# A change to a kernel

A Trainium2 kernel in raw Bass. Each change is traced through the code before it is run; then its result is given, and at the end why.

## The inputs

From the reference program:

~~~python
kernel_name = 'mk_flamingo_gated_d4_seqx_r8_41e615'
~~~

The reference program's inputs, by name, type and shape:

~~~text
x: float32 [4, 256, 256]
ctx_1024: float32 [4, 256, 128]
fside_BxSx2_0: float32 [4, 256, 2]
fside_BxS2xS2_0: float32 [4, 256, 256]
g_xattn: float32 [4]
g_ffn: float32 [4]
L0_xattn_in_proj_w: float32 [256, 128]
L0_xattn_conv_w: float32 [256, 4]
L0_xattn_conv_b: float32 [256]
L0_xattn_x_proj_w: float32 [40, 256]
L0_xattn_dt_proj_w: float32 [256, 8]
L0_xattn_dt_proj_b: float32 [256]
L0_xattn_A_log: float32 [256, 16]
L0_xattn_D: float32 [256]
L0_ffn_A: float32 [8, 64, 256]
L0_ffn_B: float32 [8, 256, 64]
L0_ffn_Wr: float32 [8, 256]
L0_ffn_br: float32 [8]
L1_xattn_Wq: float32 [256, 2048]
L1_xattn_Wk: float32 [128, 2048]
L1_xattn_Wv: float32 [128, 2048]
L1_xattn_Wo: float32 [2048, 256]
L1_xattn_gq: float32 [128]
L1_xattn_gk: float32 [128]
L1_ffn_w_gate: float32 [1024, 256]
L1_ffn_w_up: float32 [1024, 256]
L1_ffn_w_down: float32 [256, 1024]
L2_xattn_Wq: float32 [256, 256]
L2_xattn_Wkv: float32 [128, 512]
L2_xattn_Wout: float32 [256, 256]
L2_xattn_bout: float32 [256]
L2_ffn_gate_w: float32 [8, 256]
L2_ffn_w_up: float32 [8, 1024, 256]
L2_ffn_w_down: float32 [8, 256, 512]
L3_ffn_gate_w: float32 [256, 768]
L3_ffn_up_w: float32 [256, 768]
L3_ffn_down_w: float32 [768, 256]
L3_ffn_gate_scale: float32 [768]
L3_ffn_up_scale: float32 [768]
L3_ffn_down_scale: float32 [256]
~~~

## The kernel

This version passes the check below. Parts that the changes do not touch are left out, as marked.

~~~python
from contextlib import ExitStack
import numpy as np
import concourse.bass as bass
from concourse import mybir
ALU = mybir.AluOpType
ACT = mybir.ActivationFunctionType
AX = mybir.AxisListType
F32 = mybir.dt.float32
BF16 = mybir.dt.bfloat16
F16 = mybir.dt.float16
P = 128
NB, SEQ, DM = 4, 256, 256
NT = NB * SEQ // P
NTOK = NB * SEQ
DC = DM // P
CTX = 128
HALF = 512
LN_EPS = 1e-5
ROUND = 1.5 * 2.0 ** 23
# ... lines 20 to 29 left out
class Core:
    def __init__(self, nc, ctx, dram):
        self.nc, self.dram = nc, dram
        sb = lambda name, shape, dt=F32: ctx.enter_context(nc.sbuf_tensor(name, shape, dt))
        self.X = sb("X", [P, NT, DM])
# ... lines 35 to 37 left out
        self.meanvar = sb("meanvar", [P, NT, 2])
        self.rstd = sb("rstd", [P, NT])
        self.ident = sb("ident", [P, P])
        self.identh = sb("identh", [P, P], BF16)
        self.ones = sb("ones", [P, P])
        self.eps = sb("eps", [P, 1])
        self.gates = sb("gates", [P, 8])
        self.bank = ctx.enter_context(nc.psum_tensor("bank", [P, 8, HALF], F32))
        self.past = []
# ... lines 47 to 52 stand in the diff
        self.low_bias, self.low_rank8 = sb("low_bias", [P, 8]), sb("low_rank8", [P, 8])
        self.low_select = sb("low_select", [8, HALF], BF16)
        self.low_in = self.nc.alloc_semaphore(name="low_in")
    def hold_ternary(self, ctx):
        sb = lambda name, shape, dt=F32: ctx.enter_context(self.nc.sbuf_tensor(name, shape, dt))
# ... lines 58 to 60 left out
        sb = lambda name, shape, dt=F32: ctx.enter_context(self.nc.sbuf_tensor(name, shape, dt))
# ... lines 62 to 71 left out
        sb = lambda name, shape, dt=F32: ctx.enter_context(self.nc.sbuf_tensor(name, shape, dt))
        self.wup, self.wdn = sb("wup", [P, 8, DC * 2 * HALF]), sb("wdn", [P, 8, HALF // P * DM])
    def hold_rounded(self, ctx):
        sb = lambda name, shape, dt=F32: ctx.enter_context(self.nc.sbuf_tensor(name, shape, dt))
# ... lines 76 to 83 left out
class Stage:
    def __init__(self, core, name):
        self.core, self.nc, self.name = core, core.nc, name
        self.semaphores = []
    def __enter__(self):
        self.stack = ExitStack()
        self.stack.__enter__()
        self.stats_done = self.sem("stats_done")
        self.aggr_done = self.sem("aggr_done")
        self.root_done = self.sem("root_done")
        self.rstd_done = self.sem("rstd_done")
# ... lines 95 to 101 left out
    def sb(self, name, shape, dt=F32):
        return self.stack.enter_context(self.nc.sbuf_tensor(f"{self.name}_{name}", shape, dt))
    def sem(self, name):
        self.semaphores.append(self.nc.alloc_semaphore(name=f"{self.name}_{name}"))
        return self.semaphores[-1]
    def look_ahead(self):
        self.ahead_stats, self.ahead_aggr, self.ahead_root = (self.sem(n) for n in ("ahead_stats", "ahead_aggr", "ahead_root"))
    def ahead_stats_of(self, dve, tiles):
        c = self.core
        for t in tiles:
            dve.bn_stats(c.stats[:, t, :], c.X[:, t, :]).then_inc(self.ahead_stats, 1)
    def ahead_aggr_of(self, dve, tiles):
        c = self.core
# ... lines 115 to 123 stand in the diff
    def ahead_reciprocal(self, dve, h):
        cols = slice(h * NT // 2, (h + 1) * NT // 2)
        dve.wait_ge(self.ahead_root, h + 1)
        dve.reciprocal(self.core.rstd[:, cols], self.core.rstd[:, cols])
    def normalise_vector(self, dve):
        c = self.core
        for t in range(NT):
            dve.tensor_scalar(c.xn[:, t, :], c.X[:, t, :], c.meanvar[:, t, 0:1], c.rstd[:, t:t + 1],
                              ALU.subtract, ALU.mult).then_inc(self.xn_ready, 1)
    def norm_vector(self, dve, complete=None):
        c = self.core
        halves = [range(h * NT // 2, (h + 1) * NT // 2) for h in range(2)]
        for h, tiles in enumerate(halves):
            if complete is not None:
                complete(h)
            for t in tiles:
                dve.bn_stats(c.stats[:, t, :], c.X[:, t, :]).then_inc(self.stats_done, 1)
            for t in tiles:
                dve.wait_ge(self.stats_done, t + 1)
                dve.bn_aggr(c.meanvar[:, t, :], c.stats[:, t, :]).then_inc(self.aggr_done, 1)
        for h, tiles in enumerate(halves):
            cols = slice(tiles[0], tiles[-1] + 1)
            dve.wait_ge(self.root_done, h + 1)
            dve.reciprocal(c.rstd[:, cols], c.rstd[:, cols]).then_inc(self.rstd_done, 1)
            dve.wait_ge(self.rstd_done, h + 1)
            for t in tiles:
                dve.tensor_scalar(c.xn[:, t, :], c.X[:, t, :], c.meanvar[:, t, 0:1], c.rstd[:, t:t + 1],
                                  ALU.subtract, ALU.mult).then_inc(self.xn_ready, 1)
# ... lines 152 to 159 left out
    def norm_root_half(self, act, h):
        c = self.core
        cols = slice(h * NT // 2, (h + 1) * NT // 2)
        act.wait_ge(self.aggr_done, (h + 1) * NT // 2)
        act.activation(c.rstd[:, cols], c.meanvar[:, cols, 1], ACT.Sqrt, bias=c.eps[:, 0:1]).then_inc(self.root_done, 1)
    def norm_root(self, act):
        for h in range(2):
            self.norm_root_half(act, h)
    def norm_bring(self, act):
        c = self.core
        for h in range(2):
            act.wait_ge(self.turned, 4 * (h + 1))
            for k in range(DC):
                act.copy(c.xnT[:, k, h * HALF:(h + 1) * HALF], c.bank[:, 2 * k + h, :]).then_inc(self.xnT_ready, 1)
    def norm_scalar(self, act):
        self.norm_root(act)
        self.norm_bring(act)
# ... lines 177 to 185 left out
def stage_ssm(core):
    nc, d = core.nc, core.dram
    NS, TAPS, DR = 16, 4, 8
    CC = 2
# ... lines 190 to 196 left out
    with core.stage("ssm") as s:
        s.look_ahead()
        w_in, ctxT = s.sb("w_in", [P, CC * P]), s.sb("ctxT", [P, NTOK])
# ... lines 200 to 229 left out
        S = {n: s.sem(n) for n in names}
        b_in = [s.sem(f"b_in{r}") for r in range(NROW)]
        bank = core.bank
        gate = core.gates[:, 0:1]
        DT_BANK = (0, 6)
        two = lambda a: a.rearrange("p (h n) -> p h n", h=2)
# ... lines 236 to 245 left out
        with nc.Block() as block:
            @block.sync
            def _(sp):
                sp.dma_start(w_in[:, :], d["l0x_in"]).then_inc(S["in_s"], 16)
                sp.dma_start(ctxT[:, :], d["ctxT"]).then_inc(S["in_s"], 16)
# ... lines 251 to 261 left out
                sp.dma_start(core.low_select[:, :].rearrange("p (e r) -> p e r", e=8),
# ... lines 263 to 268 stand in the diff
                sp.wait_ge(S["rows_ready"], 1)
# ... lines 270 to 505 left out
            def _(dve):
                steps = [0]
                def chain(ins):
                    steps[0] += 1
                    ins.then_inc(S["step"], 1)
# ... lines 511 to 516 stand in the diff
                    raw = bank[:, 2 * k:2 * k + 2, :].rearrange("p h (b n) -> p (h b) n", b=2)
                    for back in range(1, TAPS):
                        j = TAPS - 1 - back
                        late = out[:, :, back:SEQ]
                        ins = dve.scalar_tensor_tensor(late, raw[:, :, 0:SEQ - back], conv_w[:, k, j:j + 1], late, ALU.mult, ALU.add)
                        if back < TAPS - 1:
                            chain(ins)
                    ins.then_inc(S["conv_done"], 1)
                dve.wait_ge(S["x_s"], 16)
                for t in range(NT):
                    dve.bn_stats(core.stats[:, t, :], core.X[:, t, :]).then_inc(s.stats_done, 1)
                for t in range(NT):
                    dve.wait_ge(s.stats_done, t + 1)
                    dve.bn_aggr(core.meanvar[:, t, :], core.stats[:, t, :]).then_inc(s.aggr_done, 1)
# ... lines 531 to 533 left out
                for t in range(BY_POOL):
                    dve.tensor_scalar(core.xn[:, t, :], core.X[:, t, :], core.meanvar[:, t, 0:1], core.rstd[:, t:t + 1],
                                      ALU.subtract, ALU.mult).then_inc(S["z_normal"], 1)
# ... lines 537 to 619 left out
def stage_lora_moe(core):
    nc, d = core.nc, core.dram
    NE, RANK = 8, 64
    ER = NE * RANK
    JC = ER // P
    with core.stage("lora") as s:
        wA, wB, wR, bias, rank8 = core.low_A, core.low_B, core.low_R, core.low_bias, core.low_rank8
# ... lines 627 to 637 left out
        TINY = 2.0 ** -60
        EXPONENT = 0x7F800000
# ... lines 640 to 643 left out
        core.vo_in = s.sem("vo_in")
        half_in = [s.sem(f"half_in{i}") for i in range(4)]
        weighed, sized, rooted, half_ready, sizes_clear, sizes_out = (s.sem(n) for n in (
            "weighed", "sized", "rooted", "half_ready", "sizes_clear", "sizes_out"))
# ... lines 648 to 653 stand in the diff
        bank = core.bank
        lgp = bank[:, 4, 0:2 * P].rearrange("p (h j r) -> p j h r", h=2, j=4)[:, :, :, 0:NE]
        gate = core.gates[:, 4:5]
        with nc.Block() as block:
            @block.sync
            def _(sp):
# ... lines 660 to 663 left out
                sp.dma_start(core.ctxT_in, d["ctxT"]).then_inc(half_in[1], 16)
# ... lines 665 to 671 left out
            def _(pe):
# ... lines 673 to 679 left out
                last.then_inc(l_summed, 1)
# ... lines 681 to 686 stand in the diff
                    last.then_inc(h_done, 1)
# ... lines 688 to 693 left out
                def out(t):
                    pe.wait_ge(masked, 4 * (t // 4) + 4)
                    if t >= 2:
                        pe.wait_ge(added, t - 1)
# ... lines 698 to 702 left out
                pe.wait_ge(l_brought, 1)
# ... lines 704 to 709 stand in the diff
                for t in range(NT):
# ... lines 711 to 724 left out
                pe.matmul(bank[:, 6, 0:3], core.ones[:, :], rowsum[:, :], start=True, stop=True).then_inc(sums_out, 1)
                for t in range(2, NT):
                    if t == 5:
                        pe.wait_ge(weighed, 7)
                        pe.matmul(bank[:, 5, 0:12], core.ones[:, :], sizes[:, :], start=True, stop=True).then_inc(sizes_out, 1)
                    out(t)
            @block.scalar
            def _(act):
                junk = core.wvo[:, :, :].rearrange("p h n -> p (h n)")
                wk_flat, ctxT_flat = core.wk_half[:, 0, :, :].rearrange("p h n -> p (h n)"), core.ctxT_half[:, 0, :]
                def weigh(src, kind, k):
                    cols = slice(k * NTOK, (k + 1) * NTOK)
                    act.wait_ge(sizes_clear, 1)
                    await_count(act, weighed, (0, 2, 3)[kind] + k)
                    act.activation(junk[:, cols], src[:, cols], ACT.Square, scale=2.0 ** -20,
                                   accum_out=sizes[:, 4 * kind + k:4 * kind + k + 1]).then_inc(weighed, 1)
                def high(halves, src, kind, k):
                    cols = slice(k * NTOK, (k + 1) * NTOK)
                    act.activation(halves[:, cols], src[:, cols], ACT.Copy, scale=core.half_scale[:, kind:kind + 1])
                s.norm_bring(act)
                act.wait_ge(l_summed, 1)
# ... lines 746 to 751 stand in the diff
# ... lines 752 to 768 left out
                act.activation(core.half_power[:, :], size[:, :], ACT.Sqrt, scale=2.0 ** 40).then_inc(rooted, 1)
# ... lines 770 to 779 left out
            def _(dve):
                links = [0]
                def chain(ins):
                    links[0] += 1
                    ins.then_inc(chained, 1)
                    dve.wait_ge(chained, links[0])
# ... lines 786 to 791 stand in the diff
                                        bias[:, :].unsqueeze(1).unsqueeze(1).to_broadcast([P, NT // 2, 2, NE]), ALU.add))
                chain(dve.tensor_reduce(m1[:, :], lg[:, :, :], AX.X, ALU.max))
                dve.tensor_tensor(lg[:, :, :], lg[:, :, :], wide(m1[:, :]), ALU.subtract).then_inc(shifted, 1)
                dve.wait_ge(exps, 1)
                dve.tensor_reduce(total[:, :], e8[:, :, :], AX.X, ALU.add)
                chain(dve.tensor_reduce(emax[:, :], e8[:, :, :], AX.X, ALU.max))
# ... lines 798 to 800 left out
# ... lines 801 to 806 stand in the diff
                    dve.scalar_tensor_tensor(core.X[:, t, :], bank[:, O_BANK[t % 2], 0:DM], weight[:, t:t + 1], core.X[:, t, :],
                                             ALU.mult, ALU.add).then_inc(added, 1)
                def half_scales():
                    power, scale = core.half_power[:, :], core.half_scale[:, :]
# ... lines 811 to 819 left out
                def bounded(i):
# ... lines 821 to 827 left out
                def row_sum(i):
                    dve.wait_ge(raw_in[i], 16)
                    dve.tensor_reduce(rowsum[:, i:i + 1], raw[i][:, :], AX.X, ALU.add, apply_absolute_value=True).then_inc(sums, 1)
# ... lines 831 to 861 left out
def stage_attention_16(core):
    nc, d = core.nc, core.dram
    NH, HD = 16, 128
    LN_SCALE = -0.5 * float(np.log(HD))
    P_SCALE = 2.0 ** 12
    TINY = 2.0 ** -100
    EXPONENT = 0x7F800000
    with core.stage("a16") as s:
        keys, wvo, wk, ctxT, c_half = core.keys, core.wvo, core.wk_half, core.ctxT_half, core.c_half
# ... lines 871 to 876 left out
        wq_in, wq = s.sb("wq_in", [P, 2, DC * HD]), s.sb("wq", [P, 2, 2, DC * HD], F16)
# ... lines 878 to 885 left out
        bias = s.sb("bias", [P, 2, 2])
# ... lines 887 to 891 left out
        in_s, consts = s.sem("in_s"), s.sem("consts")
        wq_loaded = [s.sem(f"wq_loaded{k}") for k in range(2)]
        names = ("backs", "wq_hi", "wq_split", "xn_hi", "xn_split", "c_hi", "c_split", "wk_split", "vo_topped", "vo_sum", "vo_step", "vo_scaled", "vo_hi_ready", "vo_split",
                 "gain_done", "k_done", "k_squared", "k_brought", "k_sums", "k_logs", "k_rows", "k_spread", "key_ready", "vo_done", "vo_ready",
# ... lines 896 to 901 stand in the diff
# ... lines 902 to 911 left out
        with nc.Block() as block:
            @block.sync
            def _(sp):
# ... lines 915 to 917 left out
                sp.dma_start(gains[:, :], d["l1x_gains"]).then_inc(in_s, 16)
# ... lines 919 to 1119 left out
            def _(act):
# ... lines 1121 to 1191 left out
                def exps(n, p, j):
# ... lines 1193 to 1197 left out
                    for q in range(2):
                        last = act.activation(prob[:, j, q, :], bank[:, 2 + j, q * SEQ:(q + 1) * SEQ], ACT.Exp,
                                              scale=q_factor[:, p, 2 * j + q:2 * j + q + 1],
                                              bias=bias[:, j, q:q + 1], accum_out=total[:, j, q:q + 1])
# ... lines 1202 to 1237 left out
                unit(2 * NH - 1, 1, True, False)
# ... lines 1239 to 1244 stand in the diff
                pool.memset(pick[:, :], 0.0).then_inc(consts, 1)
# ... lines 1246 to 1256 left out
                def key_square(n):
                    cols = slice(n % 2 * HALF, (n % 2 + 1) * HALF)
# ... lines 1259 to 1289 left out
            def _(dve):
# ... lines 1291 to 1293 left out
                def vo_tops_of(k):
                    dve.wait_ge(S["vo_ready"], 2 * k + 2)
                    dve.tensor_reduce(vo_tops[:, k:k + 1], quarter(wvo_flat, k), AX.X, ALU.max,
                                      apply_absolute_value=True).then_inc(S["vo_step"], 1)
# ... lines 1298 to 1309 left out
                def xn_low(i):
                    h, c = i // DC, i % DC
                    dve.wait_ge(S["xn_hi"], i + 1)
                    cols = slice(h * HALF, (h + 1) * HALF)
# ... lines 1314 to 1454 left out
                        unit(2 * i + p, p)
# ... lines 1456 to 1465 stand in the diff
    FC = FF // P
# ... lines 1467 to 1469 left out
    with core.stage("bit") as s:
# ... lines 1471 to 1487 left out
        consts, step = s.sem("consts"), s.sem("step")
# ... lines 1489 to 1492 left out
        negated = s.sem("negated")
# ... lines 1494 to 1499 stand in the diff
        XQ_BANK = (5, 7)
        with nc.Block() as block:
# ... lines 1502 to 1506 left out
            def _(pe):
# ... lines 1508 to 1577 left out
                for t in (NT - 2, NT - 1):
                    turn_fq(t)
# ... lines 1580 to 1586 stand in the diff
                    act.copy(xqT[:, :, t * P:(t + 1) * P], half_bf(XQ_BANK[t % 2])[:, 0:DC * P].rearrange("p (c n) -> p c n", c=DC)
# ... lines 1588 to 1618 left out
                for n in range(2 * NT):
# ... lines 1620 to 1627 left out
                    if n % 2 == 1 and n >= 5:
# ... lines 1629 to 1634 stand in the diff
                pool.wait_ge(consts, 2 * 16)
# ... lines 1636 to 1644 left out
            def _(dve):
                steps = [0]
                def chain(ins):
                    steps[0] += 1
# ... lines 1649 to 1665 stand in the diff
                    dve.wait_ge(s.xn_ready, tiles[-1] + 1)
                    chain(dve.tensor_reduce(amax[:, cols], core.xn[:, cols, :], AX.X, ALU.max, apply_absolute_value=True))
                    chain(dve.tensor_scalar(amax[:, cols], amax[:, cols], EPS, None, ALU.max))
                    chain(dve.reciprocal(qscale[:, cols], amax[:, cols]))
                    chain(dve.tensor_scalar(qscale[:, cols], qscale[:, cols], QMAX, None, ALU.mult))
                    for t in tiles[0::2]:
                        for u in (t, t + 1):
                            dve.tensor_scalar(shifted[:, u % 2, :], core.xn[:, u, :], qscale[:, u:u + 1], ROUND,
                                              ALU.mult, ALU.add).then_inc(xq_shifted, 1)
                        if t == tiles[0]:
                            chain(dve.reciprocal(back[:, cols], qscale[:, cols]))
                        for u in (t, t + 1):
                            dve.wait_ge(xq_shifted, u + 1)
                            dve.tensor_scalar(xq[:, u, :], shifted[:, u % 2, :], ROUND, QMAX - 1, ALU.subtract, ALU.min
                                              ).then_inc(xq_ready, 1)
# ... lines 1681 to 1688 stand in the diff
                    dve.wait_ge(h_done, 2 * t + 2)
                    f0, f1 = fly[:, 0, :], fly[:, 1, :]
                    pair = lambda a, m: a.rearrange("p (a two b) -> p a two b", two=2, b=m * P)
                    dve.wait_ge(h_copied, t + 1)
                    chain(dve.tensor_tensor(fly[:, 0, 0:HALF], fly2[:, :], bank[:, 4, :], ALU.add))
                    dve.tensor_tensor(fly[:, 0, HALF:FF], fly2[:, :], bank[:, 4, :], ALU.subtract).then_inc(h_read, 1)
# ... lines 1695 to 1705 left out
                    dve.tensor_scalar(fq[:, t % 2, :], f0, ROUND, QMAX - 1, ALU.subtract, ALU.min).then_inc(fq_ready, 1)
                    chain(dve.tensor_tensor(back2[:, col], amax2[:, col], out_scale[:, :], ALU.mult))
                def add(t):
# ... lines 1709 to 1721 stand in the diff
    SCALE = float(HD) ** -0.5
    FREQS = (1.0, 0.01)
    PI = 3.1415925
    TURN_HI, TURN_LO = 6.28125, 2 * float(np.pi) - 6.28125
    EXPONENT = 0x7F800000
    TINY = 1e-30
    TOP = 2.0 ** 11
    XN_TOP = float(DM) ** 0.5
# ... lines 1730 to 1737 left out
    NBLOCK = NSTEP // 2
# ... lines 1739 to 1745 stand in the diff
        later = core.wdn[:, EARLY:, :].rearrange("p e n -> p (e n)")
        q_stack = later[:, 0:NQ * NTOK // 2].bitcast(F16).rearrange("p (u n) -> p u n", u=NQ)
# ... lines 1748 to 1758 stand in the diff
        values = s.sb("values", [P, NT, NH, VW])
        tops, shift = s.sb("tops", [P, 3, 2, 2 * QUAD]), s.sb("shift", [2 * QUAD, NSH, SEQ], F16)
# ... lines 1761 to 1767 stand in the diff
                 "inv_done", "attn_ready", "attn_turned", "attnT_ready", "out_done", "bias_added", "added")
        S = {n: s.sem(n) for n in names}
        placed = [s.sem(f"placed{k}") for k in range(NSH)]
        bank = core.bank
# ... lines 1772 to 1779 left out
# ... lines 1780 to 1790 stand in the diff
# ... lines 1791 to 1799 left out
# ... lines 1800 to 1807 stand in the diff
                        pe.wait_ge(S["crossed_r"], t - 2)
                    for c in range(DC):
                        pe.matmul(bank[:, t % 3, 0:DM], core.xnT[:, c, t * P:(t + 1) * P], wq[:, c, :],
# ... lines 1811 to 1950 left out
                def turn_out(t):
# ... lines 1952 to 1954 left out
# ... lines 1955 to 1960 stand in the diff
                        turn_out(t + 1)
                    pe.wait_ge(S["attnT_ready"], t + 1)
                    if t >= 2:
                        pe.wait_ge(S["added"], t - 1)
                    for c in range(DC):
                        last = pe.matmul(bank[:, 2 + t % 2, 0:DM], attnT[:, t % 2, c, :], wout[:, c, :], start=c == 0, stop=c == DC - 1)
# ... lines 1967 to 1977 stand in the diff
                    act.wait_ge(S["values_done"], t + 1)
                    act.copy(values[:, t, :, 0:HD], bank[:, 3, 0:DM].rearrange("p (h d) -> p h d", d=HD)
                             ).then_inc(S["v_ready"], 1)
                def high(t):
# ... lines 1982 to 1984 left out
                    for k in range(2):
                        src = roped[:, t % 2, k * DM:(k + 1) * DM].rearrange("p (h d) -> p h d", d=HD)
                        dst = slots[:, t % 2, k, :, 0:3 * HD].rearrange("p h (r d) -> p h r d", d=HD)
                        dst = dst[:, :, 0:2, :] if k else dst[:, :, 0:3:2, :]
# ... lines 1989 to 2043 left out
            def _(pool):
# ... lines 2045 to 2048 left out
                pool.memset(values[:, :, :, HD:VW], 1.0).then_inc(S["values_one"], 1)
# ... lines 2050 to 2057 left out
                for t in range(NT):
# ... lines 2059 to 2063 left out
                                       ).then_inc(S["roped_ready"], 1)
# ... lines 2065 to 2071 stand in the diff
                pool.tensor_tensor(core.X[:, :, :], core.X[:, :, :], bout[:, :].unsqueeze(1).to_broadcast([P, NT, DM]), ALU.add
# ... lines 2073 to 2122 stand in the diff
                def rotate(t):
# ... lines 2124 to 2195 left out
def stage_moe(core):
    nc, d = core.nc, core.dram
    NE, FF = 8, 512
# ... lines 2199 to 2202 left out
    PAIRS, TAGS = 2 * NT, 5
# ... lines 2204 to 2213 left out
        before, ones_h = s.sb("before", [P, P], BF16), s.sb("ones_h", [P, P], BF16)
        tiles, ends, bases = (s.sb(n, [P, NE]) for n in ("tiles", "ends", "bases"))
# ... lines 2216 to 2240 left out
        turn_in = s.sem("turn_in")
# ... lines 2242 to 2248 left out
        core.x_back = [s.sem(f"x_back{h}") for h in range(2)]
# ... lines 2250 to 2252 left out
        bank = core.bank
# ... lines 2254 to 2480 left out
                def chain(ins):
                    links[0] += 1
                    ins.then_inc(chained, 1)
                    dve.wait_ge(chained, links[0])
# ... lines 2485 to 2616 left out
        w_scale = [s.sb(f"w_scale{r}", [P, NT]) for r in range(2)]
        w_scale_row = [s.sb(f"w_scale_row{r}", [P, NTOK]) for r in range(2)]
        xq = [s.sb(f"xq{r}", [P, NT, wide(r)], BF16) for r in range(2)]
        wq = [s.sb(f"wq{r}", [P, NT, wide(r)], BF16) for r in range(2)]
# ... lines 2621 to 2624 left out
        w_in, c_in, step, shift_ready = s.sem("w_in"), s.sem("c_in"), s.sem("step"), s.sem("shift_ready")
# ... lines 2626 to 2631 left out
        silu_done, a_ready, a_turned, times, added = (s.sem(n) for n in (
            "silu_done", "a_ready", "a_turned", "times", "added"))
        bank = core.bank
        gate = core.gates[:, 3:4]
        shape = lambda a: a.rearrange("p (b i) n -> p b i n", b=NB)
        tiles = lambda h: slice(NT // 2 * h, NT // 2 * (h + 1))
# ... lines 2638 to 2753 left out
                def chain(ins):
                    steps[0] += 1
                    ins.then_inc(step, 1)
                    dve.wait_ge(step, steps[0])
# ... lines 2758 to 2839 left out
def stage_fp8_ffn(core):
# ... lines 2841 to 2843 left out
    with core.stage("fp8") as s:
# ... lines 2845 to 2852 left out
        gate_up, silu_done, fused, out_done, times, added = (s.sem(n) for n in (
            "gate_up", "silu_done", "fused", "out_done", "times", "added"))
        bank = core.bank
# ... lines 2856 to 2860 left out
        with nc.Block() as block:
# ... lines 2862 to 2922 left out
            def _(dve):
# ... lines 2924 to 2930 left out
                def low_part(n):
                    dve.wait_ge(f_mid, n + 1)
                    dve.tensor_tensor(part_of(2, n), f_rest[:, n % 2, :], part_of(1, n), ALU.subtract).then_inc(f_lo, 1)
# ... lines 2934 to 2944 left out
                for t in range(NT):
                    dve.wait_ge(out_done, t // 2 + 1)
                    if t >= 2:
                        dve.wait_ge(added, t - 1)
# ... lines 2949 to 2951 left out
                    dve.scalar_tensor_tensor(core.X[:, t, :], scaled[:, t % 2, :], gate, core.X[:, t, :],
                                             ALU.mult, ALU.add).then_inc(added, 1)
# ... lines 2954 to 2959 stand in the diff
            with ExitStack() as held:
                core.hold_ternary(held)
                with ExitStack() as keys:
# ... lines 2963 to 3048 left out
~~~

## The check

Each version is built for the chip and then run in the instruction-level simulator with its race detector on. The run must end, and the outputs must be finite and agree with the reference within bounds. A version can fail by a data race, a semaphore race, a deadlock, NaN or inf, wrong values, a read of memory that it has not written, or a refusal by the build. The simulator fills memory that was never written with NaN and refuses most reads of bytes that still belong to an earlier tile. The race detector takes semaphore waits and drains, with what follows from them, as order. Queue order serves between TensorE's matmuls and transposes, except in the row-tile case below; on another engine it does not order a compute instruction's write after an earlier compute instruction's read, whatever the distance. It also counts as data races, when nothing orders them, two engines on one PSUM bank and 32-partition quadrant, reads included; two matmuls from different row tiles of one tiling mode into one bank and quadrant; and two Pool instructions in which different Q7 cores both read or both write the same 16 partitions, the cores being counted from each operand's start partition. A wait on an engine's compute instruction covers its earlier compute instructions. Most reads of SBUF or PSUM bytes last written under another tensor's name are refused, padding included.

## Change 1, to the kernel above

~~~diff
--- before.py
+++ after.py
@@ -47,6 +47,13 @@
         self.xn_rows, self.x_rows = (nc.dram_tensor(n, [NTOK + P, DM], F32).ap() for n in ("moe_xn_rows", "moe_x_rows"))
         self.dump_zero = nc.alloc_semaphore(name="dump_zero")
         self.blank = sb("blank", [P, DM])
+    def hold_angles(self, ctx):
+        sb = lambda name, shape, dt=F32: ctx.enter_context(self.nc.sbuf_tensor(name, shape, dt))
+        self.turn_q, self.turn_kv, self.turn_pos = sb("turn_q", [P, DC, DM]), sb("turn_kv", [P, 2 * DM]), sb("turn_pos", [P, NT, 2])
+        self.tall = sb("tall", [P, 4])
+        self.cos8, self.sin8 = sb("cos8", [P, NT, 2, 8]), sb("sin8", [P, NT, 2, 8])
+        self.exp_scale = sb("exp_scale", [P, 1])
+        self.turn_in = self.nc.alloc_semaphore(name="turn_in")
     def hold_low_rank(self, ctx):
         sb = lambda name, shape, dt=F32: ctx.enter_context(self.nc.sbuf_tensor(name, shape, dt))
         self.low_A, self.low_B, self.low_R = sb("low_A", [P, DC, HALF]), sb("low_B", [P, HALF // P, DM]), sb("low_R", [P, DC, 32])
@@ -115,9 +122,9 @@
         for t in tiles:
             dve.wait_ge(self.ahead_stats, t + 1)
             dve.bn_aggr(c.meanvar[:, t, :], c.stats[:, t, :]).then_inc(self.ahead_aggr, 1)
-    def ahead_roots(self, act):
+    def ahead_roots(self, act, halves=range(2)):
         c = self.core
-        for h in range(2):
+        for h in halves:
             cols = slice(h * NT // 2, (h + 1) * NT // 2)
             act.wait_ge(self.ahead_aggr, (h + 1) * NT // 2)
             act.activation(c.rstd[:, cols], c.meanvar[:, cols, 1], ACT.Sqrt, bias=c.eps[:, 0:1]).then_inc(self.ahead_root, 1)
@@ -263,6 +270,9 @@
                              d["select3"][0:8, 0:8 * P].rearrange("p (e r) -> p e r", e=8)[:, :, 0:64]).then_inc(core.low_in, 16)
                 sp.dma_start(core.low_A[:, :, :], d["l0_A"].rearrange("(c p) e -> p c e", p=P)).then_inc(core.low_in, 16)
                 sp.dma_start(core.low_B[:, :, :], d["l0_B"].rearrange("(c p) e -> p c e", p=P)).then_inc(core.low_in, 16)
+                sp.dma_start(core.turn_kv[:, :], d["l2x_kv"]).then_inc(core.turn_in, 16)
+                sp.dma_start(core.turn_q[:, :, :], d["l2x_q"].rearrange("(c p) n -> p c n", p=P)).then_inc(core.turn_in, 16)
+                sp.dma_start(core.turn_pos[:, :, :], d["pos"].rearrange("(t p) k -> p t k", p=P)).then_inc(core.turn_in, 16)
                 sp.wait_ge(S["blank_set"], 1)
                 for rows in (core.xn_rows, core.x_rows):
                     sp.dma_start(rows[NTOK:NTOK + P, :], core.blank[:, :]).then_inc(core.dump_zero, 16)
@@ -511,6 +521,8 @@
                     dve.wait_ge(S["step"], steps[0])
                 dve.memset(core.ones[:, :], 1.0).then_inc(S["set_up"], 1)
                 dve.memset(core.eps[:, :], LN_EPS).then_inc(S["set_up"], 1)
+                dve.wait_ge(S["in_s"], 2 * 16)
+                dve.tensor_reduce(core.tall[:, 3:4], ctxT[:, :], AX.X, ALU.max, apply_absolute_value=True)
                 for k in range(CC):
                     dve.wait_ge(S["tapped"], k + 1)
                     out = conv[:, k, :].rearrange("p (b n) -> p b n", b=NB)
@@ -648,6 +660,16 @@
         h_done, masked, hot_ready, hot_turned, chosen_ready, spread_done, mask_ready, weight_ready, out_done, added = (
             s.sem(n) for n in ("h_done", "masked", "hot_ready", "hot_turned", "chosen_ready", "spread_done", "mask_ready",
                                "weight_ready", "out_done", "added"))
+        FREQS = (1.0, 0.01)
+        PI = 3.1415925
+        TURN_HI, TURN_LO = 6.28125, 2 * float(np.pi) - 6.28125
+        LOW, TOP = 1e-30, 2.0 ** 11
+        XN_TOP = float(DM) ** 0.5
+        bound, power, w_scale = s.sb("bound", [P, 2]), s.sb("power", [P, 2]), s.sb("w_scale", [P, 2])
+        angle, turns, trig = (s.sb(n, [P, NT, 2, 4]) for n in ("angle", "turns", "trig"))
+        tall, pos, cos8, sin8 = core.tall, core.turn_pos, core.cos8, core.sin8
+        tall_ready, bound_done, bound_read, angles_ready, trig_done = (s.sem(n) for n in (
+            "tall_ready", "bound_done", "bound_read", "angles_ready", "trig_done"))
         GROUPS = [(j, h) for h in range(2) for j in range(JC)]
         H_BANK = (0, 1, 2, 3, 5, 6, 0, 1)
         M_BANK, O_BANK = (4, 7), (2, 3)
@@ -681,6 +703,8 @@
                 def hidden(g):
                     j, h = GROUPS[g]
                     await_count(pe, masked, g - 5)
+                    if g == 5:
+                        pe.wait_ge(bound_read, 1)
                     for c in range(DC):
                         last = pe.matmul(bank[:, H_BANK[g], :], wA[:, c, j * P:(j + 1) * P], core.xnT[:, c, h * HALF:(h + 1) * HALF],
                                          start=c == 0, stop=c == DC - 1)
@@ -704,6 +728,8 @@
                 for h in range(2):
                     last = pe.transpose(bank[:, 4, h * P:(h + 1) * P], l_rows[:, h * P:(h + 1) * P], core.ident[:, :])
                 last.then_inc(logits, 1)
+                pe.wait_ge(tall_ready, 1)
+                pe.matmul(bank[:, 6, 0:2], core.ones[:, :], bound[:, :], start=True, stop=True).then_inc(bound_done, 1)
                 hidden(1)
                 hidden(2)
                 pe.wait_ge(hot_ready, 1)
@@ -746,6 +772,9 @@
                 act.copy(l_rows[:, :], bank[:, 7, 0:SEQ]).then_inc(l_brought, 1)
                 act.wait_ge(shifted, 1)
                 act.activation(e8[:, :, :], lg[:, :, :], ACT.Exp).then_inc(exps, 1)
+                act.preload_act_table_set("trig_and_small")
+                act.wait_ge(angles_ready, 1)
+                act.activation(trig[:, :, :, :], angle[:, :, :, :], ACT.Sin).then_inc(trig_done, 1)
                 act.wait_ge(hot_turned, 1)
                 for h in range(2):
                     act.copy(chosen[:, h * HALF:(h + 1) * HALF], bank[0:NE, M_BANK[h], :]).then_inc(chosen_ready, 1)
@@ -786,6 +815,23 @@
                 s.normalise_vector(dve)
                 wide = lambda a: a.unsqueeze(2).to_broadcast([P, NT, NE])
                 mid = lambda a: a.unsqueeze(1).to_broadcast([P, NT, NE])
+                dve.wait_ge(core.turn_in, 3 * 16)
+                dve.tensor_reduce(tall[:, 0:2], core.turn_q[:, :, :], AX.X, ALU.max, apply_absolute_value=True)
+                chain(dve.tensor_reduce(tall[:, 2:3], core.turn_kv[:, 0:DM], AX.X, ALU.max, apply_absolute_value=True))
+                chain(dve.tensor_tensor(bound[:, 0:1], tall[:, 0:1], tall[:, 1:2], ALU.add))
+                dve.tensor_tensor(bound[:, 1:2], tall[:, 2:3], tall[:, 3:4], ALU.mult)
+                dve.tensor_scalar(bound[:, 0:1], bound[:, 0:1], XN_TOP, None, ALU.mult).then_inc(tall_ready, 1)
+                sines = angle[:, :, 0, :].rearrange("p t (k f) -> p t k f", f=2)
+                for f in range(2):
+                    ins = dve.tensor_scalar(sines[:, :, :, f], pos[:, :, :], FREQS[f], None, ALU.mult)
+                chain(ins)
+                chain(dve.tensor_scalar(angle[:, :, 1, :], angle[:, :, 0, :], float(np.pi) / 2, None, ALU.add))
+                chain(dve.tensor_scalar(turns[:, :, :, :], angle[:, :, :, :], 0.5 / float(np.pi), ROUND, ALU.mult, ALU.add))
+                chain(dve.tensor_scalar(turns[:, :, :, :], turns[:, :, :, :], ROUND, None, ALU.subtract))
+                for c in (TURN_HI, TURN_LO):
+                    chain(dve.scalar_tensor_tensor(angle[:, :, :, :], turns[:, :, :, :], -c, angle[:, :, :, :],
+                                                   ALU.mult, ALU.add))
+                dve.tensor_scalar(angle[:, :, :, :], angle[:, :, :, :], PI, -PI, ALU.min, ALU.max).then_inc(angles_ready, 1)
                 dve.wait_ge(core.low_in, 6 * 16)
                 dve.wait_ge(logits, 1)
                 chain(dve.tensor_tensor(lg[:, :, :].rearrange("p (j h) e -> p j h e", h=2), lgp,
@@ -801,6 +847,22 @@
                 chain(dve.reciprocal(total[:, :], total[:, :]))
                 chain(dve.scalar_tensor_tensor(coef[:, :], total[:, :], 1.0 / RANK, emax[:, :], ALU.mult, ALU.mult))
                 dve.tensor_scalar(weight[:, :], coef[:, :], gate, None, ALU.mult).then_inc(weight_ready, 1)
+                dve.wait_ge(bound_done, 1)
+                dve.tensor_scalar(power[:, :], bank[:, 6, 0:2], LOW, None, ALU.max).then_inc(bound_read, 1)
+                dve.wait_ge(bound_read, 1)
+                bits = power[:, :].bitcast(mybir.dt.uint32)
+                chain(dve.tensor_scalar(bits, bits, EXPONENT, None, ALU.bitwise_and))
+                chain(dve.reciprocal(w_scale[:, :], power[:, :]))
+                dve.tensor_scalar(power[:, :], power[:, :], 1.0 / TOP, None, ALU.mult)
+                chain(dve.tensor_scalar(w_scale[:, :], w_scale[:, :], TOP, None, ALU.mult))
+                dve.wait_ge(trig_done, 1)
+                by_kind = lambda a, kind: a[:, :, kind, :].rearrange("p t (k two) -> p t k two", two=2)
+                for kind in range(2):
+                    by = w_scale[:, kind:kind + 1]
+                    for e in range(2):
+                        dve.tensor_scalar(by_kind(cos8, kind)[:, :, :, e], trig[:, :, 1, :], by, None, ALU.mult)
+                        dve.tensor_scalar(by_kind(sin8, kind)[:, :, :, e], trig[:, :, 0, :], by, (-1.0, 1.0)[e], ALU.mult, ALU.mult)
+                dve.scalar_tensor_tensor(core.exp_scale[:, :], power[:, 0:1], float(8) ** -0.5, power[:, 1:2], ALU.mult, ALU.mult)
                 def add(t):
                     dve.wait_ge(out_done, t + 1)
                     dve.wait_ge(weight_ready, 1)
@@ -896,6 +958,7 @@
                  "added", "q_done", "q_squared", "q_ready", "q_sums", "q_logs", "q_rows", "q_turned", "q_factors", "s_done", "top", "bias_ready",
                  "exp_done", "inv_ready", "p_ready", "p_turned", "hi_ready", "pT_ready", "mix_done", "mix_hi_ready", "mix_ready", "out_done", "rounded", "tern_done")
         S = {n: s.sem(n) for n in names}
+        s.look_ahead()
         bank = core.bank
         gate = core.gates[:, 1:2]
         RING, PAIRS = 3, NH // 2
@@ -1239,6 +1302,8 @@
                 mix_high(2 * NH - 1, 0)
                 high_part(2 * NH - 1, 1)
                 mix_high(2 * NH - 1, 1)
+                act.preload_act_table_set("sqrt_and_others")
+                s.ahead_roots(act, range(1))
             @block.gpsimd
             def _(pool):
                 pool.memset(ln_scale[:, :], LN_SCALE).then_inc(consts, 1)
@@ -1456,10 +1521,14 @@
                 unit(2 * NH - 2, 0, later=False)
                 unit(2 * NH - 1, 1, later=False)
                 mix_low(2 * NH - 1, 0)
+                dve.wait_ge(S["added"], 2)
+                s.ahead_stats_of(dve, range(NT // 2))
                 bring(2 * NH - 1, 1)
+                s.ahead_aggr_of(dve, range(NT // 2))
                 mix_low(2 * NH - 1, 1)
                 for j in range(2):
                     add(1, j)
+                s.ahead_reciprocal(dve, 0)
 def stage_bitnet(core):
     nc, d = core.nc, core.dram
     FF = 1024
@@ -1494,6 +1563,7 @@
         up_done, h_copied = s.sem("up_done"), s.sem("h_copied")
         h_done, h_read, fq_ready, fq_turned, fqT_ready, out_done, added = (s.sem(n) for n in (
             "h_done", "h_read", "fq_ready", "fq_turned", "fqT_ready", "out_done", "added"))
+        s.look_ahead()
         bank = core.bank
         gate = core.gates[:, 5:6]
         half_bf = lambda b: bank[:, b, :].bitcast(BF16)
@@ -1580,7 +1650,9 @@
                     down(t)
             @block.scalar
             def _(act):
-                s.norm_root(act)
+                act.wait_ge(s.aggr_done, NT // 2)
+                act.activation(core.rstd[:, NT // 2:NT], core.meanvar[:, NT // 2:NT, 1], ACT.Sqrt, bias=core.eps[:, 0:1]
+                               ).then_inc(s.root_done, 1)
                 act.preload_act_table_set("silu_and_others")
                 def bring_xq(t):
                     act.wait_ge(xq_turned, t + 1)
@@ -1629,6 +1701,8 @@
                         bring_fq(n // 2 - 2)
                 bring_fq(NT - 2)
                 bring_fq(NT - 1)
+                act.preload_act_table_set("sqrt_and_others")
+                s.ahead_roots(act)
             @block.gpsimd
             def _(pool):
                 core.clear_past()
@@ -1649,17 +1723,18 @@
                     ins.then_inc(step, 1)
                     dve.wait_ge(step, steps[0])
                 halves = [range(h * NT // 2, (h + 1) * NT // 2) for h in range(2)]
-                for tiles in halves:
-                    for t in tiles:
+                def second_statistics():
+                    for t in halves[1]:
                         dve.bn_stats(core.stats[:, t, :], core.X[:, t, :]).then_inc(s.stats_done, 1)
-                    for t in tiles:
-                        dve.wait_ge(s.stats_done, t + 1)
+                    for i, t in enumerate(halves[1]):
+                        dve.wait_ge(s.stats_done, i + 1)
                         dve.bn_aggr(core.meanvar[:, t, :], core.stats[:, t, :]).then_inc(s.aggr_done, 1)
                 def quantize(h, tiles):
                     cols = slice(tiles[0], tiles[-1] + 1)
-                    dve.wait_ge(s.root_done, h + 1)
-                    dve.reciprocal(core.rstd[:, cols], core.rstd[:, cols]).then_inc(s.rstd_done, 1)
-                    dve.wait_ge(s.rstd_done, h + 1)
+                    if h == 1:
+                        dve.wait_ge(s.root_done, 1)
+                        dve.reciprocal(core.rstd[:, cols], core.rstd[:, cols]).then_inc(s.rstd_done, 1)
+                        dve.wait_ge(s.rstd_done, 1)
                     for t in tiles:
                         dve.tensor_scalar(core.xn[:, t, :], core.X[:, t, :], core.meanvar[:, t, 0:1], core.rstd[:, t:t + 1],
                                           ALU.subtract, ALU.mult).then_inc(s.xn_ready, 1)
@@ -1681,8 +1756,9 @@
                         if t == tiles[0]:
                             chain(dve.tensor_scalar(gback[:, cols], back[:, cols], wback[:, 0:1], None, ALU.mult))
                             dve.tensor_scalar(uback[:, cols], back[:, cols], wback[:, 1:2], None, ALU.mult).then_inc(xq_scaled, 1)
-                for h, tiles in enumerate(halves):
-                    quantize(h, tiles)
+                quantize(0, halves[0])
+                second_statistics()
+                quantize(1, halves[1])
                 dve.wait_ge(xq_scaled, 2)
                 chain(dve.tensor_scalar(out_scale[:, :], wback[:, 2:3], gate, 1.0 / 32, ALU.mult, ALU.mult))
                 def butterflies(t):
@@ -1709,13 +1785,23 @@
                     dve.wait_ge(out_done, t + 1)
                     dve.scalar_tensor_tensor(core.X[:, t, :], bank[:, 6, 0:DM], back2[:, t:t + 1], core.X[:, t, :],
                                              ALU.mult, ALU.add).then_inc(added, 1)
+                def statistics(t):
+                    dve.wait_ge(added, t + 1)
+                    s.ahead_stats_of(dve, range(t, t + 1))
                 for t in range(NT):
                     if t >= 3:
                         add(t - 3)
                     await_count(dve, fq_ready, t)
                     butterflies(t)
+                    if t >= 3:
+                        statistics(t - 3)
+                s.ahead_aggr_of(dve, range(NT // 2))
                 for t in range(NT - 3, NT):
                     add(t)
+                    statistics(t)
+                s.ahead_aggr_of(dve, range(NT // 2, NT))
+                for h in range(2):
+                    s.ahead_reciprocal(dve, h)
 def stage_attention_32(core):
     nc, d = core.nc, core.dram
     NH, HD = 32, 8
@@ -1739,7 +1825,7 @@
     NSH = 4
     with core.stage("a32") as s:
         s.look_ahead()
-        wq, wkv, wout = s.sb("wq", [P, DC, DM]), s.sb("wkv", [P, 2 * DM]), s.sb("wout", [P, DC, DM])
+        wq, wkv, wout = core.turn_q, core.turn_kv, s.sb("wout", [P, DC, DM])
         later = core.wup[:, EARLY:, :].rearrange("p e n -> p (e n)")
         prob = later[:, 0:6 * 4 * SEQ].rearrange("p (f k n) -> p f k n", f=6, k=4)
         k_stack = later[:, 6 * 4 * SEQ:].bitcast(F16).rearrange("p (u n) -> p u n", u=NQ)
@@ -1748,11 +1834,7 @@
         ctxT = later[:, NQ * NTOK // 2:]
         bout = s.sb("bout", [P, DM])
         ident16 = s.sb("ident16", [P, P], F16)
-        tall = s.sb("tall", [P, 4])
-        bound, power, w_scale, exp_scale = s.sb("bound", [P, 2]), s.sb("power", [P, 2]), s.sb("w_scale", [P, 2]), s.sb("exp_scale", [P, 1])
-        pos = s.sb("pos", [P, NT, 2])
-        angle, turns, trig = (s.sb(n, [P, NT, 2, 4]) for n in ("angle", "turns", "trig"))
-        cos8, sin8 = s.sb("cos8", [P, NT, 2, HD]), s.sb("sin8", [P, NT, 2, HD])
+        cos8, sin8, exp_scale = core.cos8, core.sin8, core.exp_scale
         straight, crossed = s.sb("straight", [P, 2, 2 * DM]), s.sb("crossed", [P, 2, 2 * DM])
         roped = s.sb("roped", [P, 2, 2 * DM])
         slots = s.sb("slots", [P, 2, 2, NH, ROWS], F16)
@@ -1761,7 +1843,7 @@
         outT = s.sb("outT", [P, 2, SEQ])
         inverse, attn = s.sb("inverse", [P, 2, 2, QUAD]), s.sb("attn", [P, NT, DM])
         attnT = s.sb("attnT", [P, 2, DC, P])
-        names = ("w_in", "pos_in", "step", "angles_ready", "trig_done", "tall_ready", "bounded", "ident16_ready",
+        names = ("w_in", "ctx_in", "ident16_ready",
                  "slots_clear", "values_one", "banks_clear", "qk_done", "values_done", "crossed_r", "roped_ready",
                  "hi_ready", "lo_ready", "v_ready", "turned32", "q_stacked", "k_stacked", "found", "top_done", "experts_in",
                  "top_turned", "shift_ready", "st_done", "exp_done", "av_done", "outT_ready", "quad_turned",
@@ -1780,11 +1862,8 @@
         with nc.Block() as block:
             @block.sync
             def _(sp):
-                sp.dma_start(wkv[:, :], d["l2x_kv"]).then_inc(S["w_in"], 16)
-                sp.dma_start(ctxT[:, :], d["ctxT"]).then_inc(S["w_in"], 16)
-                sp.dma_start(pos[:, :, :], d["pos"].rearrange("(t p) k -> p t k", p=P)).then_inc(S["pos_in"], 16)
-                for dst, n in ((wq, "l2x_q"), (wout, "l2x_out")):
-                    sp.dma_start(dst[:, :, :], d[n].rearrange("(c p) n -> p c n", p=P)).then_inc(S["w_in"], 16)
+                sp.dma_start(ctxT[:, :], d["ctxT"]).then_inc(S["ctx_in"], 16)
+                sp.dma_start(wout[:, :, :], d["l2x_out"].rearrange("(c p) n -> p c n", p=P)).then_inc(S["w_in"], 16)
                 sp.dma_start(bout[:, :], d["l2x_bout"].partition_broadcast(P)).then_inc(S["w_in"], 16)
                 for n in range(NBLOCK):
                     b, u = n // (NQ // 2), 2 * (n % (NQ // 2))
@@ -1800,8 +1879,7 @@
             @block.tensor
             def _(pe):
                 s.norm_tensor(pe)
-                pe.wait_ge(S["tall_ready"], 1)
-                pe.matmul(bank[:, 7, 0:2], core.ones[:, :], bound[:, :], start=True, stop=True).then_inc(S["bounded"], 1)
+                pe.wait_ge(S["ctx_in"], 16)
                 pe.wait_ge(s.xnT_ready, 4)
                 def project(t):
                     if t >= 3:
@@ -1955,6 +2033,7 @@
                     for c in range(DC):
                         last = pe.transpose(bank[:, t % 2, c * P:(c + 1) * P], attn[:, t, c * P:(c + 1) * P], core.ident[:, :])
                     last.then_inc(S["attn_turned"], 1)
+                pe.wait_ge(S["w_in"], 2 * 16)
                 turn_out(0)
                 for t in range(NT):
                     if t + 1 < NT:
@@ -1967,11 +2046,8 @@
                     last.then_inc(S["out_done"], 1)
             @block.scalar
             def _(act):
-                s.norm_scalar(act)
                 act.copy(ident16[:, :], core.ident[:, :]).then_inc(S["ident16_ready"], 1)
-                act.preload_act_table_set("trig_and_small")
-                act.wait_ge(S["angles_ready"], 1)
-                act.activation(trig[:, :, :, :], angle[:, :, :, :], ACT.Sin).then_inc(S["trig_done"], 1)
+                s.norm_bring(act)
                 act.wait_ge(S["slots_clear"], 2)
                 act.wait_ge(S["values_one"], 1)
                 def bring_values(t):
@@ -2065,7 +2141,7 @@
                     if t >= 1:
                         low(t - 1)
                 low(NT - 1)
-                pool.wait_ge(S["w_in"], 5 * 16)
+                pool.wait_ge(S["w_in"], 2 * 16)
                 pool.wait_ge(s.xn_ready, NT)
                 pool.tensor_scalar(bout[:, :], bout[:, :], gate, None, ALU.mult).then_inc(S["bias_added"], 1)
                 pool.wait_ge(S["bias_added"], 1)
@@ -2073,50 +2149,8 @@
                                    ).then_inc(S["bias_added"], 1)
             @block.vector
             def _(dve):
-                steps = [0]
-                def chain(ins):
-                    steps[0] += 1
-                    ins.then_inc(S["step"], 1)
-                    dve.wait_ge(S["step"], steps[0])
                 dve.memset(bank[:, 6:8, 0:SEQ], 0.0).then_inc(S["banks_clear"], 1)
-                s.norm_vector(dve)
-                dve.wait_ge(S["w_in"], 5 * 16)
-                dve.tensor_reduce(tall[:, 0:2], wq[:, :, :], AX.X, ALU.max, apply_absolute_value=True)
-                dve.tensor_reduce(tall[:, 2:3], wkv[:, 0:DM], AX.X, ALU.max, apply_absolute_value=True)
-                chain(dve.tensor_reduce(tall[:, 3:4], ctxT[:, :], AX.X, ALU.max, apply_absolute_value=True))
-                chain(dve.tensor_tensor(bound[:, 0:1], tall[:, 0:1], tall[:, 1:2], ALU.add))
-                dve.tensor_scalar(bound[:, 0:1], bound[:, 0:1], XN_TOP, None, ALU.mult)
-                dve.tensor_tensor(bound[:, 1:2], tall[:, 2:3], tall[:, 3:4], ALU.mult).then_inc(S["tall_ready"], 1)
-                dve.wait_ge(S["pos_in"], 16)
-                sines = angle[:, :, 0, :].rearrange("p t (k f) -> p t k f", f=2)
-                for f in range(2):
-                    ins = dve.tensor_scalar(sines[:, :, :, f], pos[:, :, :], FREQS[f], None, ALU.mult)
-                chain(ins)
-                chain(dve.tensor_scalar(angle[:, :, 1, :], angle[:, :, 0, :], float(np.pi) / 2, None, ALU.add))
-                chain(dve.tensor_scalar(turns[:, :, :, :], angle[:, :, :, :], 0.5 / float(np.pi), ROUND, ALU.mult, ALU.add))
-                chain(dve.tensor_scalar(turns[:, :, :, :], turns[:, :, :, :], ROUND, None, ALU.subtract))
-                for c in (TURN_HI, TURN_LO):
-                    chain(dve.scalar_tensor_tensor(angle[:, :, :, :], turns[:, :, :, :], -c, angle[:, :, :, :],
-                                                   ALU.mult, ALU.add))
-                dve.tensor_scalar(angle[:, :, :, :], angle[:, :, :, :], PI, -PI, ALU.min, ALU.max).then_inc(S["angles_ready"], 1)
-                dve.wait_ge(S["bounded"], 1)
-                chain(dve.tensor_scalar(power[:, :], bank[:, 7, 0:2], TINY, None, ALU.max))
-                bits = power[:, :].bitcast(mybir.dt.uint32)
-                chain(dve.tensor_scalar(bits, bits, EXPONENT, None, ALU.bitwise_and))
-                chain(dve.reciprocal(w_scale[:, :], power[:, :]))
-                dve.tensor_scalar(w_scale[:, :], w_scale[:, :], TOP, None, ALU.mult).then_inc(S["step"], 1)
-                dve.tensor_scalar(power[:, :], power[:, :], 1.0 / TOP, None, ALU.mult).then_inc(S["step"], 1)
-                steps[0] += 2
-                dve.wait_ge(S["step"], steps[0])
-                dve.wait_ge(S["trig_done"], 1)
-                pairs = lambda a, kind: a[:, :, kind, :].rearrange("p t (k two) -> p t k two", two=2)
-                for kind in range(2):
-                    by = w_scale[:, kind:kind + 1]
-                    for e in range(2):
-                        dve.tensor_scalar(pairs(cos8, kind)[:, :, :, e], trig[:, :, 1, :], by, None, ALU.mult)
-                        ins = dve.tensor_scalar(pairs(sin8, kind)[:, :, :, e], trig[:, :, 0, :], by, (-1.0, 1.0)[e], ALU.mult, ALU.mult)
-                chain(ins)
-                dve.scalar_tensor_tensor(exp_scale[:, :], power[:, 0:1], SCALE, power[:, 1:2], ALU.mult, ALU.mult)
+                s.normalise_vector(dve)
                 heads = lambda a: a.rearrange("p (k h n) -> p k h n", k=2, n=HD)
                 wide = lambda a: a.unsqueeze(2).to_broadcast([P, 2, NH, a.shape[-1]])
                 at = lambda a, e: a.rearrange("p (k h n two) -> p k h n two", k=2, two=2, n=HD // 2)[:, :, :, :, e]
@@ -2954,6 +2988,8 @@
 def build(nc, dram):
     with ExitStack() as ctx:
         core = Core(nc, ctx, dram)
+        angles = ctx.enter_context(ExitStack())
+        core.hold_angles(angles)
         with ExitStack() as low:
             core.hold_low_rank(low)
             stage_ssm(core)
~~~

### Trace

1. Diff in order.
- `hold_angles`: new SBUF holds and `turn_in`.
- `ahead_roots`: a `halves` argument.
- ssm sync: three DMAs on `turn_in`.
- ssm vector: `tall[:, 3:4]` from `ctxT`.
- lora: constants, `bound`/`power`/`w_scale`, `angle`/`turns`/`trig`, five semaphores; a PE matmul into bank 6; a wait in `hidden(5)`; Sin on ACT; angle and scale work on DVE.
- a16: look-ahead over tiles 0-3.
- bit: statistics for tiles 4-7 only at its start, look-ahead over all 8 tiles at its end.
- a32: aliases, `ctx_in` split from `w_in`, the angle and norm work removed.
- build: `hold_angles` enters before ssm.

2. Held space. `turn_q` 2048 B, `turn_kv` 2048, `turn_pos` 64, `tall` 16, `cos8` and `sin8` 512 each, `exp_scale` 4: 5204 B per partition for the whole kernel. a32 gives back about the same; lora gains 24 + 768 B besides. Other stages grow about 5 KiB, and their totals are not printed, so no sum can be formed.

3. `turn_in`. Three DMAs add 16 each; the only printed wait is `dve.wait_ge(core.turn_in, 3 * 16)`, the full count, so no partial count can satisfy it. As the Trainium skill's DMA page warns, only the full total shows that all bytes have landed. The semaphore comes from the core, not from `Stage.sem`, so it is not in the stage's list.

4. ssm `tall`. `dve.wait_ge(S["in_s"], 2 * 16)` precedes a reduce of `ctxT`. Could a third DMA on `in_s` meet that count? `w_in` and `ctxT` are the two printed; lines 251-261 are left out, so this cannot be decided there. Column 3 is read in lora by the same engine, after the later `step` waits, which cover the reduce.

5. lora, first DVE block. `tall[:, 0:2]` is [P,2] from [P,2,256]. The chained reduce behind it covers both. `bound[:, 0:1]` is chained, then `bound[:, 1:2]` is written, then `bound[:, 0:1]` is scaled with `tall_ready`. That increment sits on the last instruction, and a wait on it covers the earlier write. PE reads `bound` after `tall_ready`.

6. Angles. Two sine writes with the chain on the second; cosine, turns and both reductions are chained; the clamp carries `angles_ready`. ACT waits for it, writes `trig`, and DVE waits `trig_done` before reading. `angle` is not written again in the printed lines. Ordered throughout.

7. Bank 6 in lora. The matmul writes `bank[:, 6, 0:2]` right after the logits. `H_BANK` is (0,1,2,3,5,6,0,1), so groups 1 to 4 use banks 1, 2, 3, 5, and group 5 uses bank 6. Does DVE's read of bank 6 meet group 5's write? `if g == 5: pe.wait_ge(bound_read, 1)`, with the increment on the very read of bank 6. `norm_bring` reads banks 0-3, the logits sit in 4 and 7, and the row-sum matmul into bank 6 is printed after the groups' loop. Lines 711-724 are left out; in the printed lines the bank is exclusive.

8. Deadlock in lora. PE: `tall_ready` needs only `turn_in` and earlier DVE work. ACT: exps, then `angles_ready` (signalled before DVE waits for logits), then `hot_turned`. DVE: exps, weights, `bound_done` (queued on PE before `hidden(1)`), then `trig_done`. PE's `hidden(5)` needs `bound_read`, which DVE reaches before any `add`. No printed wait points backwards.

9. Scales. `power` is written with `bound_read` and waited; `bits` is chained in place; the reciprocal is chained before `power` is scaled; the chain on `w_scale` times TOP covers that scaling. `cos8`, `sin8` and `exp_scale` are then written from settled operands. The view with `two=2` has k=4, matching `trig[:, :, 1, :]` of 4. `float(8) ** -0.5` equals the old SCALE with HD 8. Inside `half_scales`, `power` is local to that function.

10. a16 tail. `dve.wait_ge(S["added"], 2)` and then `bn_stats` on tiles 0-3. If `add(p, j)` signals once per batch, 2 means batches 0 and 1, which are tiles 0-3; `add(1, j)` for two j at the end fits that. The body of `add` and the calls `add(0, j)` are left out. `ahead_aggr` reaches 4; ACT waits 4 and signals `ahead_root` 1; `ahead_reciprocal(0)` waits 1. ACT's `mix_high` precedes the root, so `mix_low` does not wait behind it.

11. bit head. `quantize(0)` uses `rstd[:, 0:4]` from the stage before. `second_statistics`: `stats_done` 1 to 4 for tiles 4-7, waits `i + 1` of 1 to 4, `aggr_done` 4. ACT waits `NT // 2` = 4 and signals `root_done` 1; `quantize(1)` waits 1, then `rstd_done` 1. `xn_ready` still reaches 4 and 8. Can `quantize(0)` block on ACT, which is now held at `aggr_done`? Its printed body waits only on `xn_ready`, `xq_shifted` and `step`, all DVE's own.

12. Slots of `shifted`. Pair 0-1 is followed by the chained `gback`, which covers its reads before pair 2-3 writes. Pair 2-3's reads are covered by the chains that open `quantize(1)`.

13. bit tail. t=3: add(0), `statistics(0)` waits `added` 1. t=7: add(4), `statistics(4)` waits 5. So `ahead_stats` is 5 when the first aggregation waits 1 to 4; then tiles 5, 6, 7; then waits 5 to 8. ACT waits 4 and 8, and `ahead_root` goes 1, 2. Does ACT overwrite `rstd` while `quantize` still reads it? `ahead_aggr` is a later DVE instruction, so its wait covers those reads. The old reads of `stats` 4-7 are ordered through `aggr_done` and `root_done`.

14. a32. The removed DVE waits were `w_in` 80, `pos_in`, `bounded`, `trig_done`. `wq` and `wkv` landed before lora's wait. `ctxT` has its own `ctx_in`, which PE waits for before projecting. `wout` and `bout` are the only two DMAs left on `w_in`, and PE and Pool both wait 32. `normalise_vector` feeds `xn_ready` to `norm_tensor`. Bank 7 keeps the memset with `banks_clear`; the old bound matmul there had overwritten two columns, so nothing rested on its value in those two. `chain` and `S["step"]` are gone; lines 2124-2195 are left out, so any use there cannot be seen.

15. Weighing. No printed line gives a fault. The riskiest new access is DVE's read of bank 6 against group 5's matmul, closed by `pe.wait_ge(bound_read, 1)`; next is the read of X tiles 0-3 in a16, held by `added` 2 on a count whose body is left out. The forecast is a pass.

Verdict before the run: it passes the check (chance of passing: 74 in 100).

### Result

The version passed the check. It also gave the right result on a Trainium2 chip.

## Why change 1 passed

A near version failed with a data race:

~~~text
RaceCondition: Single-core race (core 0)
READ(a32_wout) without proper synchronization with prior op WRITE(a32_wout) that updates a32_w_in to 16, but this READ only waited on a32_w_in >= 0 since its last clear or decrement (3 increments before that are not counted). The prior op is SDMA packets on HWDGE queue of SP (qSPDynamicHW) engines 0,1,2,3,4,5,6,7,8,9,10,11,12,13,14,15 (#80 on engine 0).
[cut]
~~~

From that version to this one:

~~~diff
--- before.py
+++ after.py
@@ -2034,4 +2034,5 @@
                         last = pe.transpose(bank[:, t % 2, c * P:(c + 1) * P], attn[:, t, c * P:(c + 1) * P], core.ident[:, :])
                     last.then_inc(S["attn_turned"], 1)
+                pe.wait_ge(S["w_in"], 2 * 16)
                 turn_out(0)
                 for t in range(NT):
~~~

The weakest place is PE's first read of `wout`. The change drops a32's DVE block with `dve.wait_ge(S["w_in"], 5 * 16)`, which stood ahead of the scale work; PE's output matmuls inherited their order from it through `tall_ready`. What remains on `w_in` in the printed lines is two DMAs, `wout` and `bout`, and Pool's wait for them does not order PE's first read.

The added `pe.wait_ge(S["w_in"], 2 * 16)` before `turn_out(0)` gives PE the order directly: 32 is the full count of both loads, so every `wout` matmul follows the landed data.

The near version differs by this line alone. Its message reports a READ of `a32_wout` that "only waited on a32_w_in >= 0" against the SP queue's write. It does not name the reader; likely it is the PE matmul with `wout[:, c, :]`, the printed use. The deciding rule is the Trainium skill's: a DMA's data is known to have landed at its semaphore's full count, and the read of `wout` needed that order here. The message shows the checker enforcing it. This version also ran correctly on a chip; the near version there: not run.

The trace in hindsight. Step 14 decided it: it set the two DMAs left on `w_in` against "PE and Pool both wait 32". Its list "The removed DVE waits were `w_in` 80, `pos_in`, `bounded`, `trig_done`" is false as a full list: replacing `norm_vector` also removed DVE's waits on `stats_done`, `root_done` and `rstd_done`; the look-ahead in bit, traced in step 13, takes their place. Step 15 ranked bank 6 and X tiles 0-3 as riskiest, while the near version broke on `wout`.

Steps 2, 4, 7, 10 and 14 rested partly on left-out lines. The pass settles, for the checker, the space total, the third-DMA doubt on `in_s`, bank 6, `added` 2 and any leftover use of `chain`.

To carry over. When a change removes one engine's wait on a DMA semaphore, check each other engine that reads the loaded buffers: it may have been ordered only through that wait and then needs another order, such as a wait for the full count itself or an order from another engine that has waited for it.
